# Six residual blocks of attention, state-space and gated layers over 64 batches

A Trainium2 kernel in Tile, and a series of changes to it. Each change is traced through the code, then its result is given.

The kernel holds the activations of all 64 batches in `xt` in SBUF and passes them through six blocks, each working on chunks of `CB = 4` batches of 128 tokens. TensorE does projections, scores and transposes into PSUM tiles from `ps`, ScalarE does activations and copies, and VectorE and GpSimd share the elementwise work. Each block's `emit` queues generators as staggered steps, so that several chunks are in flight at once. A recorder notes the boxes that each instruction reads and writes, and `order` issues an instruction only when its recorded dependencies are done and its tiles have a slot. Full-precision products are made from F32R high and low parts by `mm3`.

## The inputs

The reference program's inputs, by name, type and shape:

~~~text
x: float32 [64, 128, 128]
ctx_512: float32 [64, 77, 64]
L0_attn_Wqkv: float32 [128, 384]
L0_attn_bqkv: float32 [384]
L0_attn_Wout: float32 [128, 128]
L0_attn_bout: float32 [128]
L0_attn_omega: float32 [2, 16, 8, 32]
L0_attn_quad_nodes: float32 [2]
L0_attn_quad_weights: float32 [2]
L0_xattn_Wq: float32 [128, 1024]
L0_xattn_Wk: float32 [64, 1024]
L0_xattn_Wv: float32 [64, 1024]
L0_xattn_Wo: float32 [1024, 128]
L0_xattn_bo: float32 [128]
L0_ffn_wqkv: float32 [2, 128, 1536]
L0_ffn_q_scale: float32 [2, 64]
L0_ffn_k_scale: float32 [2, 64]
L0_ffn_wo: float32 [2, 512, 128]
L0_ffn_ln_g: float32 [2, 128]
L0_ffn_ln_b: float32 [2, 128]
L0_ffn_w1: float32 [2, 128, 682]
L0_ffn_b1: float32 [2, 682]
L0_ffn_w2: float32 [2, 341, 128]
L0_ffn_b2: float32 [2, 128]
L1_attn_norm_weight: float32 [128]
L1_attn_fwd_W_in: float32 [772, 128]
L1_attn_fwd_conv_w: float32 [512, 4]
L1_attn_fwd_conv_b: float32 [512]
L1_attn_fwd_dt_bias: float32 [4]
L1_attn_fwd_A_log: float32 [4]
L1_attn_fwd_D: float32 [4]
L1_attn_fwd_norm_w: float32 [256]
L1_attn_fwd_W_out: float32 [128, 256]
L1_attn_bwd_W_in: float32 [772, 128]
L1_attn_bwd_conv_w: float32 [512, 4]
L1_attn_bwd_conv_b: float32 [512]
L1_attn_bwd_dt_bias: float32 [4]
L1_attn_bwd_A_log: float32 [4]
L1_attn_bwd_D: float32 [4]
L1_attn_bwd_norm_w: float32 [256]
L1_attn_bwd_W_out: float32 [128, 256]
L1_attn_proj_W: float32 [128, 256]
L1_attn_proj_b: float32 [128]
L1_xattn_Wq: float32 [128, 128]
L1_xattn_bq: float32 [128]
L1_xattn_Wk: float32 [64, 128]
L1_xattn_bk: float32 [128]
L1_xattn_Wv: float32 [64, 128]
L1_xattn_bv: float32 [128]
L1_xattn_Wo: float32 [128, 128]
L1_xattn_bo: float32 [128]
L1_ffn_W1: float32 [16, 128, 64]
L1_ffn_b1: float32 [16, 64]
L1_ffn_W2: float32 [16, 64, 128]
L1_ffn_b2: float32 [16, 128]
L1_ffn_Wr: float32 [128, 16]
L1_ffn_br: float32 [16]
~~~

## The kernel

This version passes the check below. Parts that the changes do not touch are left out, as marked.

~~~python
import math
import re
from contextlib import ExitStack
import numpy as np
import concourse.bass as bass
import concourse.tile as tile
from concourse import mybir
F32 = mybir.dt.float32
BF16 = mybir.dt.bfloat16
F32R = mybir.dt.float32r
AF = mybir.ActivationFunctionType
ALU = mybir.AluOpType
AX = mybir.AxisListType
PSUM = bass.MemoryType.PSUM
P = 128
NBATCH = 64
T = 128
CK = 77
CB = 4
W = CB * T
LOG_SET = "natural_log_exp_and_others"
SILU_SET = "silu_and_others"
GELU_SET = "gelu_and_others"
BIG = 2.0 ** 100
W1, W2, W3 = (3, 2, 1)
R1, R2, R3, R4, UB = (3, 1, 1, 1, 2)
Q1, Q2, Q3 = (3, 2, 2)
U5, VB = (8, 3)
TG = ((0, 0), (0, 1), (0, 2), (0, 3))
PT = ((0, 2), (1, 2), (1, 3))
P1 = 11
AH = (2, 2, 3, 2, 4)
LB, XB, YB, ZD, PH, CO = (3, 3, 4, 3, 5, 7)
SO, OF = (12, 0)
E1, E2, E3 = (2, 4, 0)
RB, Y1, Y2 = (5, 4, 1)
FB = 4
AMB = 3
XQ = 5
BI5 = ((1,), (1,))
VIA = ()
PS1 = {"fp": (8, 1), "s": "fp", "u": "fp", "a": "fp"}
PS2 = PS3 = {"B": (5, 1), "a": (3, 1)}
PS4 = {"c": (3, 1), "a": (1, 1), "x": (1, 1), "g": (1, 1), "y": (2, 1)}
PS5 = {"s": (8, 1), "p": "s", "u": "s", "a": "s"}
LAG = 2
D1, D2, D3, D4 = (3, 1, 3, 1)
SIDES = ("left", "right")
def layout(inputs):
    f = {k: np.asarray(v) for k, v in inputs.items()}
    z = np.float32
    d = {}
    d["x"] = f["x"]
    ctx = f["ctx_512"]
    nb = ctx.shape[0]
    cT = ctx.transpose(2, 0, 1)
# ... lines 57 to 68 left out
    d["a_om"] = np.tile(om.reshape(32, 8, P), (4, 1, 1))
    d["a_s"] = f["L0_attn_quad_nodes"].reshape(1, 2)
    d["a_sp"] = np.tile(np.repeat(f["L0_attn_quad_nodes"], 32), 2).reshape(P, 1)
    d["a_wp"] = np.tile(np.repeat(f["L0_attn_quad_weights"], 32), 2).reshape(P, 1)
# ... lines 73 to 142 left out
    d["k_eye4"] = np.tile(eye, (1, 4))
    d["k_ends"] = np.stack([i != 0, i != P - 1], 1).astype(z)
    d["k_bsel"] = np.tile(np.eye(32, dtype=z), (3, 1))
# ... lines 146 to 168 left out
ENGINES = ("PE", "DVE", "ACT", "POOL", "SP", "ACTQ")
SETS = {AF.Exp: LOG_SET, AF.Ln: LOG_SET, AF.Silu: SILU_SET, AF.Gelu: GELU_SET}
SYNC = {"PE": 54.0, "ACT": 37.0, "DVE": 36.0, "POOL": 110.0, "SP": 40.0}
ENTER = {(64, 128): 206.0, (32, 128): 206.0, (128, 64): 138.0, (128, 32): 130.0}
LEAVE, BACK = 93.0, {"r": 100.0, "T": 58.0, "f": 110.0, "b": 12.0}
STICK = 3000.0
PRIO = {}
GROUP = 900.0
def box(ap):
    dims = list(ap.ap)
    row = dims[0][0]
    if len(dims) == 1 or row == 0:
        return ap.tensor.name, 0, 1 << 30, 0, 1 << 30
    p0, f0 = divmod(ap.offset, row)
    lo = hi = f0
    for st, n in dims[1:]:
        if st < 0:
            lo += st * (n - 1)
        else:
            hi += st * (n - 1)
    return ap.tensor.name, p0, p0 + dims[0][1], lo, hi + 1
def cols(ap):
    return math.prod(n for _, n in list(ap.ap)[1:])
def in_psum(ap):
    return ap.space == PSUM
def is_ap(x):
    return hasattr(x, "ap") and hasattr(x, "offset")
def tag(ap):
    return re.sub(r"(_\d+)+$", "", ap.tensor.name)
class Op:
    def __init__(s, eng, name):
        s.eng, s.name, s.calls = eng, name, []
        s.reads, s.writes, s.deps = [], [], set()
        s.occ = s.lat = 0.0
        s.part = s.set = s.key = s.kind = s.kin = None
        s.end = 0.0
        s.dual = False
        s.out, s.tiles = [], []
class Queue:
    def __init__(s, rec, eng, real):
        s.rec, s.eng, s.real = rec, eng, real
    def __getattr__(s, name):
        f = getattr(s.real, name)
        return lambda *a, **k: s.rec.add(s.eng, name, f, a, k)
class Recorder:
    def __init__(s, tc):
# ... lines 215 to 219 left out
        s.set, s.held = None, set()
        s.joined = False
        s.free = {e: 0.0 for e in ENGINES}
        s.part, s.pool_end, s.dual_end = None, 0.0, 0.0
        s.log, s.block = [], 0
    def alloc(s, pool, shape, dt, tag, name, bufs, default):
        x = pool.tile(list(shape), dt, tag=tag, name=name, bufs=bufs)
        n = bufs or default
        slot = s.slots.setdefault((id(pool), tag), [n, [], []])
        slot[2].append(x.tensor.name)
        s.tiles[x.tensor.name] = [slot, [], [], []]
        return x
    def join(s, on):
        s.joined = on
        s.last = None
    def cut(s):
        s.last = None
    def cost(s, o, eng, name, a, k):
        if eng == "PE":
            out, l = a[0], k["lhsT"] if name == "matmul" else a[1]
            n, big = cols(out), l.dtype in (F32, F32R)
            if name == "transpose":
                c = max(0.85 * n * (1 if big else 0.5), 56.0)
            elif l.dtype == F32:
                c = 2 * max(0.838 * n, 0.84 * cols(l))
            elif l.dtype == F32R:
                c = max(0.457 * n, 0.84 * cols(l))
            else:
                c = max(0.422 * n, 0.44 * cols(l))
            up = lambda v: 32 if v <= 32 else 64 if v <= 64 else 128
            part = up(list(l.ap)[0][1]), up(cols(l))
            o.kind = "T" if name == "transpose" else {F32: "f", F32R: "r"}.get(l.dtype, "b")
            pos = (box(l)[1] if part[0] < 128 else 0), (box(out)[1] if part[1] < 128 else 0)
            return c, 165.0, part, pos
        out = a[0]
        n = max([cols(out)] + [cols(x) for x in a[1:] if is_ap(x)])
        psum = any(is_ap(x) and in_psum(x) for x in list(a) + list(k.values()))
        aps = sum(is_ap(x) and cols(x) == 1 and cols(out) > 1 for x in list(a[2:]) + list(k.values()))
        if eng == "ACT":
            c = (37 if psum else 88) + 0.838 * n + 98 * aps
            return c, 125.0, None, None
        if eng == "DVE":
            o.dual = not psum
            sb = sum(is_ap(x) for x in a[1:])
            if name == "bn_stats":
                o.dual, c = False, 177
            elif name == "bn_aggr":
                o.dual, c = False, 81
            elif name == "reciprocal":
                o.dual, c = False, 62 + 6.2 * n
            elif name == "tensor_reduce":
                o.dual, c = False, 62 + 1.042 * n
            elif name == "tensor_tensor_scan":
                c = 65 + 2.083 * n
            elif name in ("tensor_scalar", "tensor_copy") and not psum:
                c = 66 + 0.52 * n + 60 * aps
            elif name == "memset":
                o.dual, c = False, 32 + 0.5 * n
            else:
                c = 64 + 1.043 * n + 30 * aps
            return c, 84.0, None, None
        if eng == "POOL":
            if name == "memset":
                return 30 + 0.85 * n, 70.0, None, None
            bc = any(is_ap(x) and list(x.ap)[-1][0] == 0 for x in a[1:])
            return 60 + (1.8 if bc else 2.27) * n, 48.0, None, None
        nbytes = 4 * cols(out) * list(out.ap)[0][1]
        return (450.0 if eng == "SP" else 60.0), 2000.0 + nbytes / 150.0, None, None
    def add(s, eng, name, f, a, k):
        k = {x: y for x, y in k.items()}
        if eng in ("ACT", "POOL") and name == "dma_start":
            e2 = "ACT" if eng == "ACT" else "POOL"
            o = s.new(e2, name, f, a, k)
            o.occ, o.lat = 60.0, 2500.0
            return o
        return s.new(eng, name, f, a, k)
    def new(s, eng, name, f, a, k):
        o = Op(eng, name)
        dma = name == "dma_start"
        c, extra, part, pos = s.cost(o, "SP" if dma else eng, name, a, k)
        w = [a[0]] + [v for x, v in k.items() if x == "accum_out"]
        r = [x for x in list(a[1:]) + [v for x, v in k.items() if x != "accum_out"] if is_ap(x)]
        if eng == "PE" and name == "matmul" and not k.get("start", True):
            r.append(a[0])
        if eng == "ACT" and name == "activation":
            o.set = SETS.get(a[2])
        o.part = part
        if eng == "PE":
            dt = k["lhsT"].dtype if name == "matmul" else a[1].dtype
            key = a[0].tensor.name, part
            p = s.last
            more = c
# ... lines 312 to 334 left out
    def edges(s):
# ... lines 336 to 339 left out
        for o in s.ops:
            for b in o.reads:
                t = s.tiles.get(b[0])
                if t is None:
                    continue
# ... lines 345 to 347 left out
            for b in o.writes:
                t = s.tiles.get(b[0])
                if t is None:
                    continue
# ... lines 352 to 354 left out
            for b in o.writes:
                t = s.tiles.get(b[0])
                if t is not None:
                    t[3].append(o)
                    inside = lambda c: b[1] <= c[1] and c[2] <= b[2] and b[3] <= c[3] and c[4] <= b[4]
                    t[1] = [x for x in t[1] if x[0] is o or not inside(x[1])] + [(o, b)]
                    t[2] = [x for x in t[2] if x[0] is o or not inside(x[1])]
            for b in o.reads:
                t = s.tiles.get(b[0])
                if t is not None:
                    t[2].append((o, b))
                    t[3].append(o)
# ... lines 367 to 374 left out
    def order(s):
# ... lines 376 to 379 left out
        for o in ops:
            ready[o.idx] = max([p.end + SYNC[o.eng] for p in o.deps if id(p) not in live], default=0.0)
            o.deps = {p for p in o.deps if id(p) in live}
            for p in o.deps:
                p.out.append(o)
            left[o.idx] = len(o.deps)
        scale = 1.0
        tot = max(sum(o.occ for o in ops if o.eng == e) for e in ENGINES)
        scale = tot / max(len(ops), 1)
        cand = {e: [] for e in ENGINES}
        for o in ops:
            if not left[o.idx]:
                cand[o.eng].append(o)
        free = s.free
        part, aset, pool_end, dual_end = s.part, s.set, s.pool_end, s.dual_end
        prio = PRIO.get(s.block, {})
        stick, stickset = prio.get("STICK", STICK), prio.get("STICKSET", 2 * STICK)
        for o in ops:
            o.prio = o.idx * scale + prio.get(o.kin, 0.0)
        done, start = [], {}
        held, place = s.held, {}
        def change(p, o, slack):
            full = (128, 128)
            if p is None or p == o.part:
                return max(0.0, BACK[o.kind] - slack) if o.part == full else 0.0
            if o.part == full:
                return BACK[o.kind]
            return (LEAVE if p == full else 0.0) + ENTER.get(o.part, 170.0)
        def room(o):
            t, need = 0.0, {}
            for x in o.tiles:
                if x not in held:
                    slot = s.tiles[x][0]
                    need[id(slot)] = need.get(id(slot), 0) + 1
                    if len(slot[1]) + slot[3].index(x) + 1 > slot[0]:
                        return None
                    t = max(t, sorted(place.setdefault(id(slot), [0.0] * slot[0]))[need[id(slot)] - 1] + SYNC[o.eng])
            return t
        while len(done) < len(ops):
            best = None
            assert any(cand.values()), "a cycle"
            for e in ENGINES:
                c, st, f = [], [], free[e]
                for o in cand[e]:
                    r = room(o)
                    if r is not None:
                        c.append(o)
                        st.append(max(f, r, ready[o.idx], pool_end if o.dual else dual_end if e == "POOL" else 0.0))
                if not c:
                    continue
                t0 = min(st)
                pick = None
                for o, t in zip(c, st):
                    if t > t0 + 1e-6:
                        continue
                    k = o.prio
                    if e == "PE" and o.part != part:
                        k += stick
                    if e == "ACT" and o.set and o.set != aset:
                        k += stickset
                    if pick is None or k < pick[0]:
                        pick = k, o
                if best is None or t0 < best[0]:
                    best = t0, e, pick[1]
            assert best, "no place for any tile"
            t, e, o = best
            cand[e].remove(o)
            extra = 0.0
            if e == "PE":
                extra = change(part, o, free[e] - max(t if t > free[e] + 1e-6 else 0.0, ready[o.idx], room(o)))
                part = o.part
            if e == "ACT" and o.set:
                if o.set != aset:
                    extra = 1290.0
                aset = o.set
            free[e] = t + extra + o.occ
            end = o.end = t + extra + o.lat
            if e == "POOL" and o.name != "dma_start":
                pool_end = end
            if o.dual:
                dual_end = end
            start[o.idx] = t
            for x in o.tiles:
                tl = s.tiles[x]
                slot = tl[0]
                if x not in held:
                    held.add(x)
                    slot[1].append(x)
                    slot[2].remove(x)
                    slot[3].remove(x)
                    pl = place.setdefault(id(slot), [0.0] * slot[0])
                    pl.remove(min(pl))
                tl[4] -= 1
                tl[5] = max(tl[5], end)
                if not tl[4] and x in slot[1]:
                    slot[1].remove(x)
                    place[id(slot)].append(tl[5])
            done.append(o)
            for q in o.out:
                ready[q.idx] = max(ready[q.idx], end + (SYNC[q.eng] if q.eng != e else 0.0))
                left[q.idx] -= 1
                if not left[q.idx]:
                    cand[q.eng].append(q)
        s.sim = [(start[o.idx], o) for o in done]
        s.part, s.pool_end, s.dual_end = part, pool_end, dual_end
        return done
    def flush(s):
        E = mybir.EngineType
        done = s.order()
        for o in done:
            if o.set and o.set != s.set:
                s.tc.nc.scalar.preload_act_table_set(o.set)
                s.set = o.set
# ... lines 493 to 500 left out
    def __init__(self):
        self.jobs = []
    def add(self, start, gen):
        self.jobs.append((start, len(self.jobs), gen))
# ... lines 505 to 520 left out
def build(tc, a, out, nb=NBATCH, blocks="123456"):
# ... lines 522 to 524 left out
    V, G = nc.vector, nc.gpsimd
    ctr = [0]
    cur = {}
    def nm(s):
        ctr[0] += 1
        return f"{s}_{ctr[0]}"
    def t(shape, tag, dt=F32, bufs=None):
        if isinstance(cur["wk"], Ahead):
            return nc.alloc(cur["wk"].pool, shape, dt, "ahead_" + tag, nm(tag), 1, 1)
        return nc.alloc(cur["wk"], shape, dt, tag, nm(tag), bufs, 2)
    def ps(tag, dt=F32):
        if isinstance(cur["ps_n"][tag], str):
            tag = cur["ps_n"][tag]
        n, banks = cur["ps_n"][tag]
        shape = [P, 512] if banks == 1 else [P, banks, 512]
        if dt == BF16:
            shape = [P, 1024]
        return nc.alloc(cur["ps"], shape, dt, tag, nm(tag), n, n)
    def mm(o, l, r, start=True, stop=True, **k):
        return nc.tensor.matmul(o, lhsT=l, rhs=r, start=start, stop=stop, **k)
    def mm3(o, l, r, start=True, stop=True):
        mm(o, l[0], r[0], start, False)
        mm(o, l[0], r[1], False, False)
        mm(o, l[1], r[0], False, stop)
    def tr(o, i, ident):
        return nc.tensor.transpose(o, i, ident)
    def wt(shape, name, dt=F32):
        return nc.alloc(cur["w"], shape, dt, name, name, None, 1)
    def load(name, eng=None):
        ap = a[name]
        x = wt(ap.shape, name)
        (eng or nc.sync).dma_start(x, ap)
        return x
    def brow(name, shape, eng=None):
        x = wt([P] + list(shape), name)
        (eng or nc.sync).dma_start(x, a[name].to_broadcast([P] + list(shape)))
        return x
    def cast(x, name, dt, shape=None):
        y = wt(shape or x.shape, name, dt)
        V.tensor_copy(y, x)
        return y
    def wsplit(parts, shape, name):
        hi, lo = wt(shape, name + "h", F32R), wt(shape, name + "l", F32R)
        for x, ix in parts:
            V.tensor_copy(hi[ix], x)
            V.tensor_tensor(lo[ix], x, hi[ix], ALU.subtract)
        return hi, lo
    def pair(x, name):
        n = x.shape[1]
        y = wt([P, 2 * n], name, F32R)
        V.tensor_copy(y[:, :n], x)
        V.tensor_tensor(y[:, n:], x, y[:, :n], ALU.subtract)
        return y
    def mmpair(o, l, w):
        n = w.shape[1] // 2
        mm(o, l[0], w, stop=False)
        mm(o[:, :n], l[1], w[:, :n], start=False)
    def stage(ap):
        x = t(ap.shape, "stage", bufs=1)
        nc.sync.dma_start(x, ap)
        return x
    def split(x, shape, tag, bufs=None, eng=None):
        hi, lo = t(shape, tag + "h", F32R, bufs), t(shape, tag + "l", F32R, bufs)
        nc.scalar.copy(hi, x)
        V.tensor_tensor(lo, x, hi, ALU.subtract)
        return hi, lo
    def rsqrt(o, i, bias):
        act(o, i, AF.Ln, bias=bias)
        act(o, o, AF.Exp, scale=-0.5)
    def after(ins, prev):
        ins.deps.update(prev)
        return ins
    st = ExitStack()
    st.enter_context(tc.manual_schedule())
    pp = st.enter_context(tc.tile_pool(name="pp", bufs=1))
# ... lines 600 to 610 left out
    def ln_stats(src):
        s6, mv, r = t([P, CB, 6], "ln6"), t([P, CB, 2], "lnmv"), t([P, CB], "lnr")
        for b in range(CB):
            V.bn_stats(s6[:, b], src[b])
            V.bn_aggr(mv[:, b], s6[:, b])
        rsqrt(r, mv[:, :, 1], eps5)
        return mv, r
    def ln_tok(src, h=None, bufs=None):
        mv, r = ln_stats(src)
        if h is None:
            h = t([P, CB, P], "htok", bufs=bufs)
        for b in range(CB):
            V.tensor_scalar(h[:, b], src[b], mv[:, b, 0:1], r[:, b:b + 1], ALU.subtract, ALU.mult)
        return h
    def to_feat(h, tag="a"):
        p = ps(tag)
        for b in range(CB):
            tr(p[:, b * T:(b + 1) * T], h[:, b], eye)
        return p
    def xs(c):
        return [xt[:, c + b] for b in range(CB)]
    def add_bias(c, row):
        v = xt[:, c:c + CB]
        G.tensor_tensor(v, v, row.unsqueeze(1).to_broadcast([P, CB, P]), ALU.add)
    def add_out(c, p):
        v = xt[:, c:c + CB].rearrange("p b d -> p (b d)")
        V.tensor_tensor(v, p, v, ALU.add)
# ... lines 638 to 640 left out
        def __init__(s):
            s.d, s.first = {}, None
        def begin(s, pool):
            s.first = s.pro(chunks[0])
            for _ in range(s.ahead):
                keep, cur["wk"] = cur["wk"], pool
                next(s.first)
                cur["wk"] = keep
                yield
        def start(s, c):
            return s.first if s.first and c == chunks[0] else s.pro(c)
    class Ahead:
        def __init__(s, pool):
            s.pool = pool
    class B1(Block):
        psum = PS1
        def load(s):
            q = nc.scalar
            s.sr, s.om = brow("a_s", [2], q), load("a_om", q)
            s.wp, s.sp = load("a_wp", q), load("a_sp", q)
            s.w, s.bqk, s.blk = load("a_w"), load("a_b"), load("k_blk")
            s.bv, s.bo, s.tri, s.wo = brow("a_bv", [P]), brow("a_bo", [P]), load("k_tri"), load("a_wo")
            for c in range(CB, nb, CB):
                nc.sync.dma_start(xt[:, c:c + CB], xin[:, c:c + CB])
# ... lines 665 to 690 left out
        def pro(s, c):
# ... lines 692 to 702 left out
            for j in range(2):
                q = ps("a")
                mm3(q, [w[:, j * P:(j + 1) * P] for w in s.w2], (hh, hl))
                qb.append(t([P, W], "qb"))
                act(qb[j], q, AF.Identity, bias=s.bqk[:, j:j + 1])
                x, hi, lo = t([P, W], "sq"), t([P, W], "sqh", F32R), t([P, W], "sql", F32R)
                act(x, q, AF.Square, bias=s.bqk[:, j:j + 1])
                act(hi, q, AF.Square, bias=s.bqk[:, j:j + 1])
                V.tensor_tensor(lo, x, hi, ALU.subtract)
                sq.append((hi, lo))
            yield
            rs = []
            for j in range(2):
                n = ps("a")
                for i in range(2):
                    mm(n, s.blk, sq[j][i], start=i == 0, stop=i == 1)
                rs.append(t([P, W], "rs"))
                rsqrt(rs[j], n, tiny)
# ... lines 721 to 725 left out
            V.tensor_tensor(d["va"][:, :, :, 0:8], v.rearrange("p (b h d) -> p b h d", b=CB, h=16),
                            s.bv.rearrange("p (h d) -> p h d", h=16).unsqueeze(1).to_broadcast([P, CB, 16, 8]),
                            ALU.add)
            qn = t([P, 2, W], "qn")
            hi, lo = t([P, 2, W], "qnh", F32R, 1), t([P, 2, W], "qnl", F32R, 1)
            for j in range(2):
                V.scalar_tensor_tensor(qn[:, j], rs[j], 1e12, qb[j], ALU.min, ALU.mult)
                nc.scalar.copy(hi[:, j], qn[:, j])
                G.tensor_tensor(lo[:, j], qn[:, j], hi[:, j], ALU.subtract)
            d["qx"] = []
# ... lines 736 to 741 left out
        def unit(s, c, g):
            d = s.d[c]
            f = t([P, 2, W], "feat", bufs=FB)
            for j in (1, 0):
                fp = ps("fp")
                mm(fp, s.omx[:, g], d["qx"][g // 2][:, j])
                act(f[:, j], fp, AF.Exp, bias=s.fb)
            V.tensor_scalar(f, f, s.lo, s.hi, ALU.max, ALU.min)
            for _ in range(W1):
                yield
            am, sc = t([P, 2, CB, T], "am", bufs=AMB), [ps("s"), ps("s")]
            nc.join(True)
            for b in range(CB):
                bs = slice(b * T, (b + 1) * T)
                for hh in range(2):
                    r = slice(64 * hh, 64 * hh + 64)
                    mm(sc[hh][:, bs], f[r, 1, bs], f[r, 0, bs])
            nc.join(False)
            tri = s.tri.unsqueeze(1).to_broadcast([P, CB, T])
            for hh in range(2):
                x, y = am[:, hh], sc[hh].rearrange("p (k t) -> p k t", k=CB)
                if 2 * (g % 4) + hh in VIA:
                    nc.scalar.copy(x, y)
                    G.tensor_tensor(x, x, tri, ALU.mult)
                else:
                    V.tensor_tensor(x, y, tri, ALU.mult)
            for _ in range(W2):
                yield
            d["am", g] = am
            if g % 2 == 0:
                return
            u = ps("u")
            nc.join(True)
            for b in range(CB):
                for j in range(4):
                    mm(u[32 * j:32 * j + 32, b * T:(b + 1) * T], d["va"][:, b, 2 * g - 2 + j],
                       d["am", g - 1 + j // 2][:, j % 2, b], tile_position=(0, 32 * j))
            nc.join(False)
            us = t([P, W], "us1")
            nc.scalar.copy(us, u)
            for _ in range(W3):
                yield
# ... lines 784 to 791 left out
            V.tensor_tensor(o[:, :, 2 * g - 2:2 * g + 2], uv[:, :, :, 0:8],
                            den.unsqueeze(3).to_broadcast([P, CB, 4, 8]), ALU.mult)
            if g < 7:
                return
            yield
            op = to_feat(o.rearrange("p b h d -> p b (h d)"))
            oT = t([P, W], "oT")
            nc.scalar.copy(oT, op)
            yield
            y = ps("a")
# ... lines 802 to 804 left out
        def emit(s, S, hook):
            for i, c in enumerate(chunks):
                S.add(8 * i, s.start(c))
                for g in range(8):
                    S.add(8 * i + P1 + g, s.unit(c, g))
            S.add(8 * max(len(chunks) - 2, 0) + 9, hook)
    def softmax8(sc, scale, n, biased=()):
        m, d = t([P, 2, 4], "mx", bufs=4), t([P, 8], "dn", bufs=4)
        p = t([P, 8, n], "prob", bufs=3)
        for i, x in enumerate(sc):
            sv, pi = x[:, :4 * n].rearrange("p (h k) -> p h k", h=4), p[:, 4 * i:4 * i + 4]
            if i in biased:
                V.tensor_reduce(m[:, i], sv, AX.X, ALU.max, negate=True)
                for h in range(4):
                    act(pi[:, h], sv[:, h], AF.Exp, scale=scale, bias=m[:, i, h:h + 1])
            else:
                V.tensor_reduce(m[:, i], sv, AX.X, ALU.max)
                V.tensor_tensor(pi, sv, m[:, i].unsqueeze(2).to_broadcast([P, 4, n]), ALU.subtract)
                act(pi, pi, AF.Exp, scale=scale)
        return p, d
    def normalise(p, d, n):
        V.tensor_reduce(d, p, AX.X, ALU.add)
        V.reciprocal(d, d)
        G.tensor_tensor(p, p, d.unsqueeze(2).to_broadcast([P, 8, n]), ALU.mult)
# ... lines 829 to 836 left out
    class B2(Block):
        psum = PS2
        ahead = AH[0]
        def load(s):
            s.bo = brow("c_bo", [P])
        def setup(s):
            A, B = t([P, 8, P], "qx", bufs=XQ), t([P, 8, P], "qx", bufs=XQ)
            def part(name, q):
                ap = a[name][:, 8 * q:8 * q + 8]
                x = t(ap.shape, "am", bufs=AMB)
                nc.sync.dma_start(x, ap)
                return x
# ... lines 849 to 917 left out
        def emit(s, S, hook):
            for i, c in enumerate(chunks):
                S.add(8 * i, s.start(c))
                for k in range(8):
                    S.add(8 * i + 8 + k, s.unit(c, k // 2, k % 2))
            S.add(8 * max(len(chunks) - 2, 0) + 9, hook)
    class B3(Block):
        psum = PS3
        ahead = AH[1]
        def load(s):
            s.wo, s.w2 = load("f_wo"), load("f_w2")
            s.lg, s.lb, s.b1, s.b2 = (load(n) for n in ("f_lg", "f_lb", "f_b1", "f_b2"))
# ... lines 930 to 953 left out
        def halves(s, y):
            return [y[0:64, :, 0:T], y[64:128, :, 1:T + 1]]
        def resplit(s, c):
            d = s.d[c]
            sh = d["ys"][:, :, 0:T]
            hi, lo = t([P, CB, T], "yh", F32R, 2), t([P, CB, T], "yl", F32R, 2)
            nc.scalar.copy(hi, sh)
            G.tensor_tensor(lo, sh, hi, ALU.subtract)
            d["hs"] = hi, lo
        def pro(s, c):
            d = s.d[c] = {}
            h = ln_tok(xs(c), bufs=1)
            yield
            p = to_feat(h)
# ... lines 968 to 970 left out
            yv = s.halves(y)
            nc.scalar.copy(yv[0], p3[0:64])
            V.tensor_copy(yv[1], p3[64:128])
            yield
            s.resplit(c)
        def unit(s, c, l, b):
# ... lines 977 to 982 left out
            va = t([P, 8, 64], "va", bufs=8)
            nc.scalar.copy(va.rearrange("p h d -> p (h d)"), v)
            sq = t([P, 2, 512], "fsq", bufs=1)
            for j in range(2):
                act(sq[:, j], qk[j], AF.Square)
            n2 = t([P, 16], "n2")
            V.tensor_reduce(n2, sq.rearrange("p j (h d) -> p (j h) d", h=8), AX.X, ALU.add)
            t1, t2 = t([P, 2, 8, 64], "t1"), t([P, 2, 8, 64], "t2", bufs=1)
            for j in range(2):
                V.tensor_tensor(t1[:, j], qk[j].rearrange("p (h d) -> p h d", h=8),
                                s.rot[:, l, 0, j].unsqueeze(1).to_broadcast([P, 8, 64]), ALU.mult)
                r4 = s.rot[:, l, 1, j].unsqueeze(1).to_broadcast([P, 8, 64]).rearrange("p h (u d) -> p h u d", u=2)
                V.tensor_tensor(t2[:, j].rearrange("p h (u d) -> p h u d", u=2),
                                qk[j].rearrange("p (h u d) -> p h u d", h=8, u=2)[:, :, ::-1], r4, ALU.mult)
            G.tensor_tensor(t1, t1, t2, ALU.add)
            act(n2, n2, AF.Ln, bias=tiny)
            act(n2, n2, AF.Exp, scale=-0.5)
            G.tensor_scalar(n2, n2, 1e12, None, ALU.min)
            tv = t1.rearrange("p j h d -> p (j h) d")
            G.tensor_tensor(tv, tv, n2.unsqueeze(2).to_broadcast([P, 16, 64]), ALU.mult)
            for _ in range(D1):
                yield
            qkT = t([P, 2, 4, T], "qkT", bufs=1)
            for j in range(2):
                tp = ps("B")
                for g in range(4):
                    tr(tp[:, g * T:(g + 1) * T], t1[:, j, 2 * g:2 * g + 2].rearrange("p h d -> p (h d)"), eye)
                nc.scalar.copy(qkT[:, j].rearrange("p g t -> p (g t)"), tp)
            for _ in range(D2):
                yield
            sc = [ps("B"), ps("B")]
            nc.join(True)
            for g in range(4):
                for i in range(2):
                    r = slice(64 * i, 64 * i + 64)
                    mm(sc[i][:, g * T:(g + 1) * T], qkT[r, 0, g], qkT[r, 1, g], start=g == 0, stop=False)
            nc.join(False)
            for i in range(2):
                mm(sc[i], eyeb, s.band.unsqueeze(1).to_broadcast([P, 4, P]), start=False)
            p, dn = softmax8(sc, 1.0, T, (0, 1))
            normalise(p, dn, T)
            for _ in range(D3):
                yield
            pt = transp8(p, T, "B")
            for _ in range(D4):
                yield
            u = ps("a")
            for g in range(4):
                for i in range(2):
                    mm(u[64 * i:64 * i + 64, g * T:(g + 1) * T], va[:, 2 * g + i], pt[:, 4 * i + g])
            if b == 0:
                d["oT"] = t([P, 4, W], "f_oT", bufs=1)
            nc.scalar.copy(d["oT"][:, :, b * T:(b + 1) * T], u.rearrange("p (g t) -> p g t", g=4))
            if b == CB - 1:
                yield
                yield from s.ffn(c, l)
        def ffn(s, c, l):
            d = s.d[c]
            ys, yv = d["ys"], s.halves(d["ys"])
            w = ps("a")
            for g in range(4):
                mm(w, s.wo[:, l, g], d["oT"][:, g], start=g == 0, stop=g == 3)
            w3 = w.rearrange("p (b t) -> p b t", b=CB)
            for i in range(2):
                V.tensor_tensor(yv[i], w3[64 * i:64 * i + 64], yv[i], ALU.add)
            yield
            p = ps("a")
            for b in range(CB):
                tr(p[:, b * T:(b + 1) * T], ys[:, b, 0:T], eye)
            f = t([P, CB, T], "ftok", bufs=1)
            h = ln_tok([p[:, b * T:(b + 1) * T] for b in range(CB)], f)
            yield
            hs = split(to_feat(h), [P, W], "fT", 1)
            yield
            gl = ag = t([P, 3, W], "gl", bufs=1)
            for g in range(3):
                pg = ps("a")
                mm3(pg, [x[:, l, 3 + g] for x in s.w1], hs)
                act(gl[:, g], pg, AF.Identity, bias=s.b1[:, l, 3 + g:4 + g])
                if g == 1:
                    yield
            act(gl, gl, AF.Gelu)
            for g in range(3):
                pg = ps("a")
                mm3(pg, [x[:, l, g] for x in s.w1], hs)
                V.scalar_tensor_tensor(ag[:, g], pg, s.b1[:, l, g:g + 1], gl[:, g], ALU.add, ALU.mult)
# ... lines 1069 to 1087 left out
        def emit(s, S, hook):
# ... lines 1089 to 1093 left out
            for c in chunks[-LAG:] if LAG else []:
                seq.append((c, 1))
            pos = {}
            k = 4
            for c, l in seq:
                if l:
                    k = max(k, pos[c] + 4 + 9 + D1 + D2 + D3 + D4 + 2)
                pos.setdefault(c, k)
                if l == 0:
                    S.add(k - 4, s.start(c))
                for b in range(CB):
                    S.add(k + b, s.unit(c, l, b))
                k += CB
            S.add(k - 4, hook)
    class B4(Block):
        psum = PS4
        ahead = AH[2]
        def load(s):
            s.nw, s.wdt, s.cw, s.cb, s.dd, s.gw = (
                load(n) for n in ("m_nw", "m_wdt", "m_cw", "m_cb", "m_d", "m_gw"))
            s.dtb, s.al, s.pb = brow("m_dtb", [8]), brow("m_al", [8]), brow("m_pb", [P])
            s.eye4, s.ends, s.bself = load("k_eye4"), load("k_ends"), load("k_bsel")
        def setup(s):
            act(s.al, s.al, AF.Exp)
            V.tensor_scalar(s.al, s.al, -1.0, None, ALU.mult)
            s.bsel = cast(s.bself, "bselb", BF16)
            s.F = wt([P, 2, 2, P], "mF")
            x = t([P, 8, P], "probT", bufs=2)
            wo, pw = x[:, 0:4].rearrange("p (d j) m -> p d j m", d=2), x[:, 4:6]
            nc.sync.dma_start(wo, a["m_wout"])
            nc.sync.dma_start(pw, a["m_pw"])
# ... lines 1125 to 1131 left out
            for d in range(2):
                x = t([P, 8, P], "probT", bufs=2)
                nc.sync.dma_start(x[:, 0:6], a["m_win"][:, d])
                V.tensor_scalar(x[:, 0:6], x[:, 0:6], s.nw, None, ALU.mult)
                full = [g for g in range(4) if (d, g) in PT]
                part = [k for k in range(6) if k - 2 not in full]
                w = wsplit([(x[:, k], (slice(None), i)) for i, k in enumerate(part)], [P, len(part), P], f"win{d}")
                for i, k in enumerate(part):
                    s.win[d, k] = [y[:, i] for y in w]
                for g in full:
                    r = t([P, 8, P], "probT", bufs=2)[:, 0:4]
                    nc.sync.dma_start(r, a["m_cwr"][d:d + 1, g].to_broadcast([P, 4, P]))
                    V.tensor_tensor(r, r, x[:, g + 2:g + 3].to_broadcast([P, 4, P]), ALU.mult)
                    s.wf[d, g] = wsplit([(r, slice(None))], [P, 4, P], f"wf{d}{g}")
            s.wdt = pair(s.wdt, "wdts")
            s.one = wt([P, 1], "one")
            V.memset(s.one, 1.0 / 256)
            s.zero = wt([P, CB + 1, 4], "zero")
            V.memset(s.zero, 0.0)
            s.logs, s.silus, s.ready, s.count = [], [], [], 0
        def log(s, *a, **k):
            if s.count:
                s.logs.append(lambda: act(*a, **k))
            else:
                s.silus.append(act(*a, **k))
        def wait(s):
            n = s.count
            while s.count == n > 0:
                yield
        def cluster(s):
            s.ready = [after(f(), s.silus) for f in s.logs] if s.count else s.silus
            s.logs, s.silus = [], []
            s.count += 1
            yield
        def silu(s, o, i, **k):
            s.silus.append(after(act(o, i, AF.Silu, **k), s.ready))
        def pro(s, c):
            D = s.d[c] = {}
# ... lines 1170 to 1241 left out
        def conv(s, c, d, g):
            D = s.d[c]
# ... lines 1244 to 1264 left out
            a3, p3 = (y.rearrange("p (b t) -> p b t", b=CB) for y in (acc, p1))
            if (d, g) in TG:
                tmp = t([P, W], "tap")
                act(tmp, p1, AF.Identity, scale=s.cw[:, d, g, 2:3])
                t3 = tmp.rearrange("p (b t) -> p b t", b=CB)
            for k in range(3, 0, -1):
                o, i = cut(k)
                if k == 1 and (d, g) in TG:
                    G.tensor_tensor(a3[:, :, o], a3[:, :, o], t3[:, :, i], ALU.add)
                else:
# ... lines 1275 to 1279 left out
        def ssd(s, c, d, b):
            D = s.d[c]
            x_ = D["x", d]
            bs = slice(b * T, (b + 1) * T)
            bc = ps("x")
            for hh in range(4):
                k = b * 8 + d * 4 + hh
                mm(bc[:, hh * T:(hh + 1) * T], s.bsel[:, k:k + 1].to_broadcast([96, P]), D["dT"])
            L = t([P, 4 * T], "L", bufs=LB)
            if d == 0:
# ... lines 1290 to 1296 left out
            gs = t([P, T], "gs", bufs=4)
            nc.scalar.copy(gs, gp[:, :T])
            xd = t([P, 4, 64], "xd", bufs=LB)
            V.tensor_tensor(xd, gp[:, T:3 * T].rearrange("p (h d) -> p h d", h=4),
                            D["dt"][:, b, 4 * d:4 * d + 4].unsqueeze(2).to_broadcast([P, 4, 64]), ALU.mult)
            L3 = L.rearrange("p (h t) -> p h t", h=4)
            G.tensor_tensor(L3, gs.unsqueeze(1).to_broadcast([P, 4, T]), L3, ALU.mult)
            for _ in range(E1):
                yield
# ... lines 1306 to 1308 left out
            bp = slice(b % 2 * T, b % 2 * T + T)
            for hh in range(4):
                mm(y[64 * (hh % 2):64 * (hh % 2) + 64, hh // 2, bp], xd[:, hh], L3[:, hh])
            if b == 0:
                D["gy", d] = t([P, 2, W], "gy", bufs=YB)
            gy = D["gy", d]
            if b % 2:
                b2 = slice((b - 1) * T, (b + 1) * T)
                for j in range(2):
                    V.scalar_tensor_tensor(gy[:, j, b2], x_[:, j, b2], s.dd[:, d, j:j + 1], y[:, j], ALU.mult, ALU.add)
                G.tensor_tensor(gy[:, :, b2], gy[:, :, b2], x_[:, 4:6, b2], ALU.mult)
            if b < CB - 1:
                return
            sq = t([P, 2, W], "gsq", bufs=1)
            act(sq, gy, AF.Square)
            for _ in range(E2):
                yield
            v = y[:, 0]
            for b in range(CB):
                for j in range(2):
                    mm(v[:, b:b + 1], sq[:, j, b * T:(b + 1) * T], s.one, start=j == 0, stop=j == 1)
            rr = t([P, CB], "rr", bufs=4)
            V.tensor_scalar(rr, v[:, :CB], 1e-5, None, ALU.add)
            s.log(rr, rr, AF.Ln)
            s.log(rr, rr, AF.Exp, scale=-0.5)
            yield from s.wait()
            for _ in range(E3):
                yield
            o = ps("a")
            for b in range(CB):
                bs = slice(b * T, (b + 1) * T)
                for j in range(2):
                    mm(o[:, bs], gy[:, j, bs], s.F[:, d, j], start=j == 0, stop=j == 1)
            for b in range(CB):
                V.scalar_tensor_tensor(xt[:, c + b], o[:, b * P:(b + 1) * P], rr[:, b:b + 1], xt[:, c + b],
                                       ALU.mult, ALU.add)
# ... lines 1345 to 1354 left out
    class B5(Block):
        psum = PS5
        ahead = AH[3]
        def load(s):
            s.wq, s.bq, s.wk, s.bk, s.wv, s.wo, s.sel4 = (
                load(n) for n in ("i_wq", "i_bq", "i_wk", "i_bk", "i_wv", "i_wo", "k_sel4"))
            s.bv, s.bo = brow("i_bv", [P]), brow("i_bo", [P])
        def setup(s):
            V.tensor_scalar(s.bq, s.bq, 1.0 / math.sqrt(8.0), None, ALU.mult)
            s.vi = []
            for i in range(VB):
                x = wt([CK, CB, 16, 32], f"vi{i}")
                G.memset(x, 0.0)
                s.vi.append(x)
        def pro(s, c):
            d = s.d[c] = {}
            cT = t([64, CB, CK], "ctxT")
            nc.sync.dma_start(cT, a["ctxT"][:, c:c + CB])
            h = ln_tok(xs(c))
            add_bias(c, s.bo)
            yield
# ... lines 1376 to 1380 left out
            kbd = d["kbd"] = t(S4, "kbd")
            G.tensor_tensor(kbd, kT.unsqueeze(2).to_broadcast(S4),
                            s.sel4.unsqueeze(1).unsqueeze(3).to_broadcast(S4), ALU.mult)
            yield
            vp = ps("a")
# ... lines 1386 to 1436 left out
        def emit(s, S, hook):
            for i, c in enumerate(chunks):
                S.add(8 * i, s.start(c))
                for k in range(8):
                    S.add(8 * i + U5 + k, s.unit(c, k // 2, k % 2))
            S.add(8 * max(len(chunks) - 2, 0) + 9, hook)
# ... lines 1443 to 1445 left out
        def load(s):
            s.b2f, s.wr, s.b1f = load("e_b2"), load("e_wr"), load("e_b1")
            s.br, s.idx = brow("e_br", [16]), brow("k_idx", [16])
# ... lines 1449 to 1539 left out
        def emit(s, S, hook):
            for i, c in enumerate(chunks):
                S.add(8 * i, s.start(c))
                for g in range(8):
                    S.add(8 * i + 8 + g, s.unit(c, g))
            S.add(8 * max(len(chunks) - 2, 0) + 9, hook)
# ... lines 1546 to 1549 left out
    def open_w(i):
        wpools[i] = tc.tile_pool(name=f"w{i}", bufs=1, side=SIDES[i % 2])
        cur["w"] = wpools[i].__enter__()
        seq[i].load()
# ... lines 1554 to 1565 left out
    for i, blk in enumerate(seq):
# ... lines 1567 to 1569 left out
        with tc.tile_pool(name=f"wk{i}", bufs=2, side=SIDES[(i + 1) % 2]) as wk, \
                tc.tile_pool(name=f"ps{i + 1}", bufs=1, space=PSUM) as pq:
# ... lines 1572 to 1576 left out
            S = Steps()
# ... lines 1578 to 1586 left out
def kernel(**inputs):
# ... lines 1588 to 1591 left out
    aps = {n: nc.dram_tensor(n, v.shape, mybir.dt.from_np(v.dtype), kind="ExternalInput").ap() for n, v in d.items()}
    out = nc.dram_tensor("out", (NBATCH, T, P), F32, kind="ExternalOutput").ap()
# ... lines 1594 to 1598 left out
~~~

## The check

Each version is built for the chip and then run in the instruction-level simulator with its race detector on. The run must end, and the outputs must be finite and agree with the reference within bounds. A version can fail by a data race (a PSUM bank conflict among them), a semaphore race, a deadlock, NaN or inf, wrong values, a read of memory that it has not written, or a refusal by the build. The simulator fills memory that was never written with NaN and refuses most reads of bytes that still belong to an earlier tile. Tile gives a tile its slot at its first write; tiles of one tag take their slots in the order in which the code first writes them, while other ready work may be reordered; a deadlock over slots is found when the kernel is built.

## Change 1, to the kernel above

~~~diff
--- before.py
+++ after.py
@@ -997,7 +997,7 @@
             G.tensor_tensor(t1, t1, t2, ALU.add)
             act(n2, n2, AF.Ln, bias=tiny)
             act(n2, n2, AF.Exp, scale=-0.5)
-            G.tensor_scalar(n2, n2, 1e12, None, ALU.min)
+            V.tensor_scalar(n2, n2, 1e12, None, ALU.min)
             tv = t1.rearrange("p j h d -> p (j h) d")
             G.tensor_tensor(tv, tv, n2.unsqueeze(2).to_broadcast([P, 16, 64]), ALU.mult)
             for _ in range(D1):
@@ -1011,15 +1011,15 @@
             for _ in range(D2):
                 yield
             sc = [ps("B"), ps("B")]
+            for i in range(2):
+                mm(sc[i], eyeb, s.band.unsqueeze(1).to_broadcast([P, 4, P]), stop=False)
             nc.join(True)
             for g in range(4):
                 for i in range(2):
                     r = slice(64 * i, 64 * i + 64)
-                    mm(sc[i][:, g * T:(g + 1) * T], qkT[r, 0, g], qkT[r, 1, g], start=g == 0, stop=False)
+                    mm(sc[i][:, g * T:(g + 1) * T], qkT[r, 0, g], qkT[r, 1, g], start=False, stop=g == 3)
             nc.join(False)
-            for i in range(2):
-                mm(sc[i], eyeb, s.band.unsqueeze(1).to_broadcast([P, 4, P]), start=False)
-            p, dn = softmax8(sc, 1.0, T, (0, 1))
+            p, dn = softmax8(sc, 1.0, T)
             normalise(p, dn, T)
             for _ in range(D3):
                 yield
@@ -1050,7 +1050,8 @@
             for b in range(CB):
                 tr(p[:, b * T:(b + 1) * T], ys[:, b, 0:T], eye)
             f = t([P, CB, T], "ftok", bufs=1)
-            h = ln_tok([p[:, b * T:(b + 1) * T] for b in range(CB)], f)
+            nc.scalar.copy(f.rearrange("p b t -> p (b t)"), p)
+            h = ln_tok([f[:, b] for b in range(CB)], f)
             yield
             hs = split(to_feat(h), [P, W], "fT", 1)
             yield
@@ -1106,7 +1107,7 @@
                 k += CB
             S.add(k - 4, hook)
     class B4(Block):
-        psum = PS4
+        psum = {"c": (3, 1), "a": (1, 1), "x": (1, 1), "g": (1, 1), "y": (2, 1)}
         ahead = AH[2]
         def load(s):
             s.nw, s.wdt, s.cw, s.cb, s.dd, s.gw = (
~~~

In B3 the n2 clamp moves to VectorE, the band matmul opens the score groups, softmax8 takes its unbiased path, ffn normalises in place from an SBUF copy, and B4 writes PS4 out. Two things are to be checked: whether every qkT product in sc accumulates onto the band, and whether ln_tok reads each slice of f for its statistics before overwriting it.

`PS3` gives "B" as `(5, 1)`, so the two tiles of `sc` are one 2 KiB bank each. The band matmul into `sc[i]` keeps the default `start=True`: it writes all 512 columns on 128 partitions of its own bank and sets their bits. The eight products carry `start=False`, for which `new` appends `a[0]` to their reads, so each depends on the band write. The Trainium skill (PSUM — Partial Sum Buffer) states that such a matmul adds where the bit is set. Each 128-column slice takes one product, so every score is band plus product once. `softmax8` then subtracts the row maximum and applies Exp at scale 1.0, the function the bias form computed.

`nc.scalar.copy` fills all 512 columns of `f`, which the four `bn_stats` read. `rsqrt` reads `mv[:, :, 1]`, all four batches, and every `tensor_scalar` takes a column of `r`. All statistics are therefore taken before the first overwrite. Each overwrite reads and writes exactly `f[:, b]`, element for element. The clamp on `n2` and the written-out `psum` keep their values.

Verdict: it passes the check.

Result: the version passed the check.

## Change 2, to the kernel above

~~~diff
--- before.py
+++ after.py
@@ -27,7 +27,7 @@
 Q1, Q2, Q3 = (3, 2, 2)
 U5, VB = (8, 3)
 TG = ((0, 0), (0, 1), (0, 2), (0, 3))
-PT = ((0, 2), (1, 2), (1, 3))
+PT = ((0, 2), (1, 2))
 P1 = 11
 AH = (2, 2, 3, 2, 4)
 LB, XB, YB, ZD, PH, CO = (3, 3, 4, 3, 5, 7)
@@ -1321,12 +1321,12 @@
                 return
             sq = t([P, 2, W], "gsq", bufs=1)
             act(sq, gy, AF.Square)
+            G.tensor_tensor(sq[:, 0], sq[:, 0], sq[:, 1], ALU.add)
             for _ in range(E2):
                 yield
             v = y[:, 0]
             for b in range(CB):
-                for j in range(2):
-                    mm(v[:, b:b + 1], sq[:, j, b * T:(b + 1) * T], s.one, start=j == 0, stop=j == 1)
+                mm(v[:, b:b + 1], sq[:, 0, b * T:(b + 1) * T], s.one)
             rr = t([P, CB], "rr", bufs=4)
             V.tensor_scalar(rr, v[:, :CB], 1e-5, None, ALU.add)
             s.log(rr, rr, AF.Ln)
~~~

The change removes (1, 3) from PT, and in ssd sums the halves of sq on GpSimd so that one matmul per column of v replaces two. Two things are to be checked: whether each column of v receives both halves' squares once and survives its neighbours' start flags, and whether conv for (1, 3) finds win[1, 5] written and applies every tap.

`act(sq, gy, AF.Square)` writes 2 × 128 squares per token, and the GpSimd add replaces `sq[:, 0]` by the sum of both halves, reading what Square wrote. Each matmul then contracts the 128 partitions of `sq[:, 0]` with `s.one`, which is 1/256, so a column of `v` is the mean of all 256 squares, each taken once. Its read of `sq[:, 0]` follows the add through the recorded boxes. All four matmuls use the default `start=True`. The Trainium skill (PSUM — Partial Sum Buffer) states that this clears bits over the bank, not data; since no column needs a second matmul, each keeps its overwritten value until `V.tensor_scalar(rr, v[:, :CB], ...)` reads it.

For d = 1, `full` is now [2] and `part` is [0, 1, 2, 3, 5]. `wsplit` fills five slabs, and `s.win[1, 5]` is slab 4, split from `x[:, 5]`. In `conv`, `for k in range(3, 0, -1)` makes three trips, 3, 2 and 1. `TG` holds only pairs with d = 0, so (1, 3), like (1, 0) and (1, 1) before it, takes the `else` branch on each trip and none waits for a `t3` that was never made.

Verdict: it passes the check.

Result: the version passed the check.

## Change 3, on top of change 2

~~~diff
--- before.py
+++ after.py
@@ -27,7 +27,7 @@
 Q1, Q2, Q3 = (3, 2, 2)
 U5, VB = (8, 3)
 TG = ((0, 0), (0, 1), (0, 2), (0, 3))
-PT = ((0, 2), (1, 2))
+PT = ((0, 2), (1, 2), (1, 3))
 P1 = 11
 AH = (2, 2, 3, 2, 4)
 LB, XB, YB, ZD, PH, CO = (3, 3, 4, 3, 5, 7)
@@ -1321,7 +1321,6 @@
                 return
             sq = t([P, 2, W], "gsq", bufs=1)
             act(sq, gy, AF.Square)
-            G.tensor_tensor(sq[:, 0], sq[:, 0], sq[:, 1], ALU.add)
             for _ in range(E2):
                 yield
             v = y[:, 0]
~~~

The change puts (1, 3) back into PT and removes the GpSimd add over the halves of sq, leaving the single matmul per column of v. Two things are to be checked: whether v still receives the squares of all the features that the 1/256 in s.one averages over, and whether conv for (1, 3) uses only weights that setup writes in wf[1, 3].

`act(sq, gy, AF.Square)` writes both halves of `sq`, 2 × 128 squared features per token, and `V.memset(s.one, 1.0 / 256)` divides by all 256. In the version it starts from, the GpSimd add folded `sq[:, 1]` into `sq[:, 0]` before the matmul. With that line gone, `mm(v[:, b:b + 1], sq[:, 0, b * T:(b + 1) * T], s.one)` contracts only the 128 squares of the first half and still scales by 1/256. The second half is squared and never enters the column.

For d = 1, `full` is [2, 3] and `part` is [0, 1, 2, 3]. The loop over `full` multiplies the four taps of `m_cwr` for g = 3 by `x[:, 5:6]`, and `wsplit` writes `s.wf[1, 3]` as `[P, 4, P]` high and low parts, so those weights are in place.

What decides is `v`. With equal halves it is half the mean square, so `rr`, its Ln and Exp at -0.5, is 1.414 times too large. `V.scalar_tensor_tensor(xt[:, c + b], ...)` multiplies `o` by it in both directions and every chunk, and `xt` carries the wrong sum on to the output.

Verdict: it gives wrong values.

Result: the version gave wrong values.

~~~text
output 0 (64, 128, 128): relative error 7.994e-02 (under 2e-2 is asked for); farthest at (53, 69, 120): 3.6086902618408203 for -1.6163407564163208
~~~
